# A change to a kernel

A Trainium2 kernel in raw Bass. Each change is traced through the code before it is run; then its result is given, and at the end why.

## The inputs

From the reference program:

~~~python
kernel_name = 'mk_gnn_preln_d1_gnn_r8_646952'
_drawn_inputs = setup_inputs
def setup_inputs(seed: int=0):
    np.random.seed(seed)
    _w = jnp.asarray
    def _rec_inputs():
        import jax
        import jax.numpy as jnp
        _gk = jax.random.key(seed)
        x = -0.000202 + 1 * jax.random.normal(jax.random.fold_in(_gk, 1), (12500, 64), jnp.float32)
        src = jax.random.randint(jax.random.fold_in(_gk, 2), (200000,), 0, 12500, jnp.int32)
        dst = jax.random.randint(jax.random.fold_in(_gk, 3), (200000,), 0, 12500, jnp.int32)
        _o = jnp.argsort(dst, stable=True)
        src = src[_o]
        dst = dst[_o]
        edge_attr_64 = -8.16379e-05 + 0.999858 * jax.random.normal(jax.random.fold_in(_gk, 12), (200000, 64), jnp.float32)
        return (x, src, dst, edge_attr_64)
    x, src, dst, edge_attr_64 = _rec_inputs()
    def _L0_gnn_setup():
        import jax, jax.numpy as jnp
        import numpy as np
        N_NODES = 12500
        N_EDGES = 200000
        IN_SIZE = 64
        OUT_SIZE = 64
        N_HEADS = 2
        NEG_SLOPE = 0.2
        BN_EPS = 1e-05
        key = jax.random.key(seed)
        ks = jax.random.split(key, 8)
        atom = jax.random.normal(ks[0], (N_NODES, IN_SIZE), dtype=jnp.float32)
        bond = jax.random.normal(ks[1], (N_EDGES, IN_SIZE), dtype=jnp.float32)
        W = jax.random.normal(ks[2], (IN_SIZE, OUT_SIZE * N_HEADS), dtype=jnp.float32) * 0.1
        attn_l = jax.random.normal(ks[3], (N_HEADS, OUT_SIZE), dtype=jnp.float32) * 0.1
        attn_r = jax.random.normal(ks[4], (N_HEADS, OUT_SIZE), dtype=jnp.float32) * 0.1
        bn_gamma = jnp.ones((OUT_SIZE,), dtype=jnp.float32)
        bn_beta = jnp.zeros((OUT_SIZE,), dtype=jnp.float32)
        src = jax.random.randint(ks[5], (N_EDGES,), 0, N_NODES, dtype=jnp.int32)
        dst = jax.random.randint(ks[6], (N_EDGES,), 0, N_NODES, dtype=jnp.int32)
        return {'atom': atom, 'bond': bond, 'W': W, 'attn_l': attn_l, 'attn_r': attn_r, 'bn_gamma': bn_gamma, 'bn_beta': bn_beta, 'src': src, 'dst': dst}
    _L0_gnn_all = _L0_gnn_setup()
    _L0_gnn_in = {k: v for k, v in _L0_gnn_all.items() if k in ('W', 'attn_l', 'attn_r', 'bn_gamma', 'bn_beta')}
    del _L0_gnn_all
    return {'x': x, 'src': src, 'dst': dst, 'edge_attr_64': edge_attr_64, 'L0_gnn_W': _L0_gnn_in['W'], 'L0_gnn_attn_l': _L0_gnn_in['attn_l'], 'L0_gnn_attn_r': _L0_gnn_in['attn_r'], 'L0_gnn_bn_gamma': _L0_gnn_in['bn_gamma'], 'L0_gnn_bn_beta': _L0_gnn_in['bn_beta']}
def setup_inputs(seed=0):
    import zlib
    import numpy as np
    out = dict(_drawn_inputs(seed))
    spreads = {'L0_gnn_bn_gamma': (1.0, 0.2), 'L0_gnn_bn_beta': (0.0, 0.1)}
    factors = {}
    for name, (base, spread) in spreads.items():
        noise = np.random.default_rng([zlib.crc32(name.encode()), seed]).standard_normal(out[name].shape)
        drawn = base * np.exp(spread * noise) if base else spread * noise
        out[name] = jnp.asarray(drawn.astype(out[name].dtype))
    for name, factor in factors.items():
        out[name] = (out[name] * factor).astype(out[name].dtype)
    return out
~~~

## The kernel

This version passes the check below. Parts that the changes do not touch are left out, as marked.

~~~python
import concourse.bass as bass
from concourse import mybir
from contextlib import ExitStack
N, E, F, H = 12500, 200000, 64, 2
P = 128
EPP = 2
GROUP = P * EPP
WIN = 32
CG = 16
CT = CG * EPP
NQ = 4
GQ, TQ = CG // NQ, CT // NQ
RAW = 2
LEAD = 5
CHUNK = CG * GROUP
OC = P // CG
NCH = -(-E // CHUNK)
NGR = -(-E // GROUP)
NGP = NCH * CG
RP = 112
RG = NGP // RP
assert RP * RG == NGP
FULL = E // GROUP
TAIL = E - FULL * GROUP
assert FULL + 1 == NGR
FH = F + H
NB4 = 4
NOG = -(-NCH // OC)
OWC = H * OC * NB4
EPAD = NGP * GROUP
NACC = N + WIN
NP_, NB = 125, 100
assert NP_ * NB == N
PS = (0, 112, 125)
EW_ROWS = 12512
F1 = F + 1
BIG = 1.0e37
NEG_SLOPE, LN_EPS, BN_EPS = 0.2, 1e-5, 1e-5
BP = 96
GT = 125
SROW = H + H * (F + 1)
assert E % GT == 0 and N % GT == 0
NR = 2
ZBL = NP_ * NR
NZ = N // ZBL
assert NZ * ZBL == N
LAG = 2
BN6 = 6
PRE = NZ - 6
NH = N // EPP
ROW_BUFS = 4
ROW_FIRST = NCH - 1
BATCH = 16
BATCHES = (3, 2)
ROW_SPAN, ROW_SHARE = 8, 5
COL_G = 12
COL_FIRST = NCH
COL_BUFS = 4
COL_BATCH = 32
COL_BATCHES = (6, 1)
COL_ROUND = sum(COL_BATCHES)
def col_tiles(c):
    if c < COL_FIRST:
        return []
    return [(j, COL_G) for j in range(1 if c % 4 == 1 or c == NCH - 1 else EPP)]
def cols_upto(c):
    return sum(len(col_tiles(i)) for i in range(c + 1))
def col_batches_upto(c):
    n = cols_upto(c) * P // COL_BATCH
    return n - n // COL_ROUND, n // COL_ROUND
def row_tiles(c):
    if c < ROW_FIRST:
        return []
    if c == NCH - 1:
        return [(0, NGR - 1 - c * CG)]
    m = c - ROW_FIRST
    return [(EPP - 1, CG - 1)] if (m + 1) * ROW_SHARE // ROW_SPAN > m * ROW_SHARE // ROW_SPAN else []
ROW_CHUNKS = [c for c in range(NCH) if row_tiles(c)]
def rows_of_tile(c, j, g):
    return min(P, E - (c * CG + g) * GROUP - j * P)
def rows_due(n):
    return sum(rows_of_tile(c, *row_tiles(c)[0]) for c in ROW_CHUNKS[n % ROW_BUFS:n + 1:ROW_BUFS])
ZIN = NZ - 1
def z_upto(c):
    return max(0, min(c - LAG + 1 + 2 * (c == NCH - 1), ZIN))
def gnn_kernel(nc, x, src, dst, ea, w_l, gb_l, src_l, src_q, src_c, dst_l, dst_pad, dst_n, dst_r, base_l, base_q, base_o, ea_t, out):
    f32, i32, u8 = mybir.dt.float32, mybir.dt.int32, mybir.dt.uint8
    ALU, ACT, AX = mybir.AluOpType, mybir.ActivationFunctionType, mybir.AxisListType
    def view(ap, dims, off=0):
        return bass.AP(ap.tensor, ap.offset + off, [list(ap.ap[0])] + [list(d) for d in dims])
    with ExitStack() as ctx:
        def sb(name, shape, dt=f32):
            return ctx.enter_context(nc.sbuf_tensor(name, shape, dt))
        def sem(name):
            return ctx.enter_context(nc.semaphore(name))
        h_tab = nc.dram_tensor("h_tab", (N, FH), f32, kind="Internal").ap()
        er_tab = nc.dram_tensor("er_tab", ((EW_ROWS + WIN) * H,), f32, kind="Internal").ap()
        hT_tab = nc.dram_tensor("hT_tab", (F, N), f32, kind="Internal").ap()
        state_tab = nc.dram_tensor("state_tab", (N, SROW), f32, kind="Internal").ap()
        acc = sb("acc", [P, H, NACC])
        accf = acc[:, :, :].rearrange("p h n -> p (h n)")
        GS, ES, BS = CT * FH, CT * F1, CG // 2 * GROUP
        XR = GS + ES + BS
        work = sb("work", [P, XR + NZ * NR * F])
        assert XR <= NZ * NR * F and (NCH - 1) % 2 == 0 and EPP * NH == N
        gat = [view(work[:, :], [[CG * FH, EPP], [FH, CG], [1, FH]], i * XR) for i in range(2)]
        edge = [view(work[:, :], [[CG * F1, EPP], [F1, CG], [1, F1]], i * XR + GS) for i in range(2)]
        bt = [view(work[:, :], [[GROUP, CG // 2], [1, GROUP]], i * XR + GS + ES) for i in range(2)]
        xres = view(work[:, :], [[NR * F, NZ], [1, NR * F]], XR)
        zT = view(accf, [[NP_, NZ], [1, NP_]])
        Z_IN = NZ - 5
        HALF = F // H
        CP = P - HALF
        hT_cols = view(acc[CP:P, 0, :], [[NACC, H], [1, N]])
        onehot = sb("onehot", [P, CT, WIN])
        scaled = sb("scaled", [P, CT, H, WIN])
        ohT_i = sb("ohT_i", [P, NB4, GROUP], i32)
        ohT = ohT_i[:, :, :].bitcast(f32)
        srcI = sb("srcI", [P, NCH, EPP, CG], i32)
        rel_i = sb("rel_i", [P, NCH, EPP, CG], i32)
        rel = rel_i[:, :, :, :].bitcast(f32)
        er_run = sb("er_run", [P, NOG, WIN, H])
        er_idx = sb("er_idx", [P, NOG], i32)
        er_all = sb("er_all", [P, NOG * OWC])
        er_st = sb("er_st", [P, NB4, H, CG])
        own = sb("own", [P, NB4, CG])
        elh = sb("elh", [P, 2, EPP, H, CG])
        offs = sb("offs", [P, P], i32)
        coffs, coffs_t, coffs_u = (sb(n, [P, EPP * P], i32) for n in ("coffs", "coffs_t", "coffs_u"))
        row_tile = sb("row_tile", [P, ROW_BUFS, FH])
        cols = sb("cols", [P, COL_BUFS, H, P])
        col_w = sb("col_w", [P, H, H, CG])
        raw_mv = sb("raw_mv", [P, 2, EPP, CG])
        ident = sb("ident", [P, P])
        ones = sb("ones", [P, P])
        iota_i = sb("iota_i", [P, WIN], i32)
        part_i = sb("part_i", [P, 1], i32)
        part = sb("part", [P, 1])
        zero1 = sb("zero1", [P, 1])
        wlr = sb("wlr", [P, 2 * H])
        wlr2 = sb("wlr2", [P, EPP * 2 * H])
        wpair = sb("wpair", [P, CG // 2, H, CG])
        wb = sb("wb", [P, H, F])
        flag = sb("flag", [P, 1], i32)[BP:BP + 1]
        flag_n = sb("flag_n", [P, 2])[BP:BP + 1]
        wz = sb("wz", [F1, H, F1])
        gb = sb("gb", [P, 2])
        R2 = H * CG
        s_low = sb("s_low", [R2, GROUP])
        sdif = sb("sdif", [R2, GROUP])
        pT = sb("pT", [R2, GROUP])
        drow_i = sb("drow_i", [R2, GROUP + 2], i32)
        pen = sb("pen", [R2, GROUP + 1])
        pen_first = sb("pen_first", [R2, GROUP])
        pen_last = sb("pen_last", [R2, GROUP])
        lanes = sb("lanes", [P, max(3 * GROUP, NGP)])
        scans = lanes[0:R2, 0:2 * GROUP]
        fw, bw = scans[:, 0:GROUP], scans[:, GROUP:2 * GROUP]
        mx = lanes[0:R2, 2 * GROUP:3 * GROUP]
        bases = lanes[BP:BP + 1, 0:NGP].bitcast(i32)
        TAILC, HEADC, CONNF, LINKF, CONNB, LINKB = range(6)
        ends = sb("ends", [R2, 6, R2])
        rows = sb("rows", [R2, 6, R2])
        tail_in = sb("tail_in", [1, H, CG + 1])
        head_in = sb("head_in", [1, H, CG + 1])
        carry = sb("carry", [R2, 2, R2])
        cin, cout = (carry[0:1, i, :].rearrange("p (h g) -> p h g", h=H) for i in range(2))
        cc = sb("cc", [R2, 2, R2])
        fmax = sb("fmax", [1, H, 1])
        fdif = sb("fdif", [1, H])
        fexp = sb("fexp", [1, H])
        rden = sb("rden", [P, NR, H])
        zw = sb("zw", [P, NR, H, F])
        zn = sb("zn", [P, 2, NR, F])
        stats = sb("stats", [P, NZ * BN6 + 3])
        raw_stats = sb("raw_stats", [P, 2])
        pre = stats[:, PRE * BN6:PRE * BN6 + 3]
        fold = sb("fold", [P, 2, P])
        eps1 = sb("eps1", [P, 1])
        col = sb("col", [P, 9])
        BOTH, MU, AVG, DEV, VAR, STD, SCALE, SHIFT = (slice(a, b) for a, b in ((0, 2), (2, 3), (3, 4), (4, 5), (5, 6), (6, 7),
                                                                              (7, 8), (8, 9)))
        xln = view(accf, [[F, NB], [1, F]])
        tln = view(accf, [[F, NB], [1, F]], NB * F)
        GW = GROUP + 1
        hrow = view(accf, [[FH, NB], [1, FH]], 2 * NB * F)
        o = 2 * NB * F + NB * FH
        drw_i = view(accf, [[GW, RG], [1, GW]], o).bitcast(i32)
        taken = [o + RG * GW]
        def lend(*dims):
            size = 1
            for d in dims:
                size *= d
            taken[0] += size
            assert taken[0] <= H * NACC
            step_, ap = size, []
            for d in dims:
                step_ //= d
                ap.append([step_, d])
            return view(accf, ap, taken[0] - size)
        zrow = lend((EW_ROWS + WIN - N) * H)[0:1]
        wall, wtmp = lend(3, H * F), lend(H * F)
        Wd, alb, arb = (wall[:, i, :] for i in range(3))
        wB = lend(H, P)[0:F]
        odd = view(accf, [[GROUP, RG], [1, GROUP]], NB * F)[0:RP]
        assert RG * GROUP <= NB * F
        odd_n, wide = lend(2), lend(RG)
        ln_a, ln_b, er = lend(NB), lend(NB), lend(NB, H)
        g_mean, g_var = raw_mv[:, 0], raw_mv[:, 1]
        base_b, base_4 = lend(NGP).bitcast(i32), lend(NCH, NB4).bitcast(i32)
        prod = view(scaled[:, :, :, :], [[CG * F, EPP], [F, CG], [1, F]])
        due = lend(3, NCH - LAG)[BP:BP + 1]
        due_all = lend(NCH - LAG).bitcast(i32)
        due_i = due_all[BP:BP + 1]
        CLEAR = [(taken[0], H * NACC), (0, NB * F), (NB * F, 2 * NB * F), (2 * NB * F, taken[0])]
        given = [0]
        def piece(*dims):
            size = 1
            for d in dims:
                size *= d
            given[0] += size
            assert given[0] <= XR
            step_, ap = size, []
            for d in dims:
                step_ //= d
                ap.append([step_, d])
            return view(work[:, :], ap, given[0] - size)[0:GT]
# ... lines 228 to 233 left out
        pt = [ctx.enter_context(nc.psum_tensor(f"pt{i}", [P, 512], f32)) for i in range(2)]
        p_s = ctx.enter_context(nc.psum_tensor("p_s", [P, 512], f32))
        p_m = ctx.enter_context(nc.psum_tensor("p_m", [P, 512], f32))
        p_r = ctx.enter_context(nc.psum_tensor("p_r", [P, 512], f32))
        p_q = ctx.enter_context(nc.psum_tensor("p_q", [P, 512], f32))
        po = [ctx.enter_context(nc.psum_tensor(f"po{i}", [P, 512], f32)) for i in range(2)]
        sT_ps = p_s[0:R2, 0:GROUP]
        p_e = p_m[:, 0:H * CT].rearrange("p (h j g) -> p h j g", h=H, j=EPP)
        fb_ps = p_m[0:F1, 64:64 + H]
        tgt = p_m[:, 128:128 + NCH * NB4]
        iota = p_m[:, 512 - WIN:512]
        sL = p_r[0:R2, 0:GROUP]
        drow = p_r[0:R2, 0:GROUP + 2]
        mx_ps = p_r[0:R2, GROUP:2 * GROUP]
        odd_ps = p_r[:, 0:1]
        ln_m, ln_r = p_r[:, 0:NB], p_r[:, NB:2 * NB]
# ... lines 250 to 252 left out
        QS = [(0, 24), (24, 48), (48, 72), (72, 100)]
        TURN = [(0, 2)] + [(b, b + 4) for b in range(2, NZ, 4)]
        assert TURN[-1][1] == NZ
        AFF = [(0, 2), (2, 6), (6, 10), (10, 18), (18, 26), (26, 38), (38, NZ)]
        OUT = [(0, 2), (2, 6), (6, 14), (14, 22), (22, 30), (30, 38), (38, 46), (46, NZ)]
# ... lines 258 to 310 left out
        v_steps = sem("v_steps")
# ... lines 312 to 369 left out
        def base_regs(c, g0, g1, which=mybir.EngineType.DVE):
            return list(nc.values_load_multi_w_load_instructions(
                bases[0:1, c * CG + g0:c * CG + g1], engines=[which], min_val=0, max_val=N,
                skip_runtime_bounds_check_because="bases was clamped to [0, N] when it was made")[1])
        def groups_in(c):
            return min(CG, NGR - c * CG)
        def sums_of(c):
            if c < NCH - 1:
                return [(0, 8), (8, CG)]
            return [(g, min(g + 4, groups_in(c))) for g in range(0, groups_in(c), 4)]
        def sum_home(c, g):
            if c < NCH - 1:
                return po[g // 8], (g % 8) * H * WIN
            return (po[0], po[1], pt[1], p_s)[g // 4], (g % 4) * H * WIN
        SUMS = 2 * (NCH - 1) + len(sums_of(NCH - 1))
        def tiles_of(c, k):
            return [(j, g) for g in range(k * GQ, (k + 1) * GQ) for j in range(EPP)
                    if (c * CG + g) * GROUP + j * P < E
                    and (j, g) not in row_tiles(c) + col_tiles(c)]
        def far_regs(c, o0, o1):
            return nc.values_load_multi_w_load_instructions(
                offs[c:c + 1, o0:o1], engines=[mybir.EngineType.SP], min_val=0, max_val=(N - 1) * FH * 4,
                skip_runtime_bounds_check_because="src and dst hold numbers of nodes")[1]
        col_batches = [(c, j, r0) for c in range(NCH) for j, g in col_tiles(c) for r0 in range(0, P, COL_BATCH)]
        assert len(col_batches) <= COL_ROUND * (NCH - COL_FIRST)
        def col_regs(c, o0, o1, which):
            return nc.values_load_multi_w_load_instructions(
                coffs[c:c + 1, o0:o1], engines=[which], min_val=0, max_val=N - 1,
                skip_runtime_bounds_check_because="src and dst hold numbers of nodes")[1]
        h_bytes = h_tab.rearrange("n f -> (n f)").bitcast(u8)
        def gathers_upto(c, k):
            return sum(len(tiles_of(i, k)) for i in range(c % 2, c + 1, 2))
        def if_flag(eng, which):
            eng.wait_ge(flag_ok, 1)
            r = nc.values_load(flag, engines=[which], min_val=0, max_val=1)
            return eng.If(r != 0)
        def z_bank(b):
            return {NZ - 4: po[0], NZ - 3: pt[0], NZ - 1: po[0]}.get(b, p_q)
        assert z_upto(NCH - 2) == NZ - 4
        def z_turned(b):
            return z_bank(b)[:, NR * H * F1:NR * H * F1 + NP_]
        def z_seen(c):
            return list(range(z_upto(c - 2), z_upto(c - 1)))
        HT = [(i, min(i + 4, NB // EPP)) for i in range(0, NB // EPP, 4)]
        HT_OF = [[n for n, (i, _) in enumerate(HT) if b0 <= i * EPP < b1] for b0, b1 in QS]
        assert all(EPP * HT[n][1] <= b1 for ns, (_, b1) in zip(HT_OF, QS) for n in ns)
        def hT(n):
            if n % 4 < 2:
                return view(onehot[:, :, :], [[NP_, 4], [1, NP_]], (n % 2) * 4 * P)
            return view(cols[:, :, :, :], [[NP_, 4], [1, NP_]], (n % 2) * 4 * P)
        def ht_bank(n):
            return view(pt[n % 2][:, :], [[NP_, 4], [1, NP_]])
        ENG = mybir.EngineType
# ... lines 423 to 425 left out
        def _(sp):
# ... lines 427 to 429 left out
            def load_bond(c):
                if c >= 2:
                    sp.wait_ge(bond_turned, NQ * (c - 1))
                    sp.wait_ge(bond_scored, c - 1)
                sp.dma_start(bt[c % 2], ea_t[c]).then_inc(bt_in[c % 2], 16)
            def load_dst(c):
                if c >= 1:
                    sp.wait_ge(er_added, c)
                sp.dma_start(ohT_i[:, :, :].rearrange("p b e -> p (b e)"), dst_n[c]).then_inc(near_in, 16)
                if c >= 1:
                    sp.wait_ge(drow_free, c)
                sp.dma_start(drow_i[:, :], dst_r[c]).then_inc(drow_in, 16)
            load_bond(0)
            sp.dma_start(bases[:, :], base_l.rearrange("(p e) -> p e", p=1)).then_inc(bases_in, 16)
            sp.dma_start(base_b, bass.AP(base_l.tensor, 0, [[0, P], [1, NGP]])).then_inc(base_in, 16)
            for a in range(CG // NB4):
                sp.dma_start(base_4[a * WIN:(a + 1) * WIN].rearrange("p c b -> p (c b)"),
# ... lines 447 to 468 left out
            def load_rows(c, part):
                b0 = sum(BATCHES) * (c - ROW_FIRST + 1) + part * BATCHES[0]
                for n, r0 in batches[b0:b0 + BATCHES[part]]:
                    if n >= ROW_BUFS:
                        sp.wait_ge(e_ok, NQ * (ROW_CHUNKS[n - ROW_BUFS] + 1))
                    for p, r in enumerate(far_regs(ROW_CHUNKS[n], r0, r0 + BATCH), r0):
                        sp.dma_start(row_tile[p:p + 1, n % ROW_BUFS, :].bitcast(u8),
                                     h_bytes[bass.ds(r, FH * 4)].rearrange("(o f) -> o f", o=1)
                                     ).then_inc(rows_in[n % ROW_BUFS], 16)
# ... lines 478 to 524 left out
        def _(pool):
# ... lines 526 to 564 left out
            def keep_step_late(c, at):
                last = c == NCH - 1
                if at == 1:
                    pool.wait_ge(sums_made, 2 * (c - 1))
                elif at == (13 if last else 17):
                    pool.wait_ge(p_turned, c - (c == LEAD or last))
                elif last and at == 22:
                    pool.wait_ge(sums_made, 2 * c)
            def gather(c, k):
                q = c % 2
                if c >= 2:
                    pool.wait_ge(e_ok, NQ * (c - 2) + k + 1)
                for n, (j, g) in enumerate(tiles_of(c, k), EPP * GQ * k):
                    keep_step(c, n)
                    row = gat[q][:, j, g, 0:F] if c < RAW else gat[q][:, j, g, :]
                    pool.indirect_dma_start(out=row, out_offset=None, in_=x if c < RAW else h_tab,
                                            in_offset=bass.IndirectOffsetOnAxis(ap=srcI[:, c, j, g:g + 1], axis=0)
                                            ).then_inc(gat_in[q][k], 16)
# ... lines 583 to 590 left out
            for q in range(NOG):
                n = min(P, NGP - q * P)
                pool.indirect_dma_start(out=er_run[0:n, q].rearrange("p n h -> p (n h)"), out_offset=None, in_=er_runs,
                                        in_offset=bass.IndirectOffsetOnAxis(ap=er_idx[0:n, q:q + 1], axis=0)
# ... lines 595 to 602 left out
                def wait_for(producer, count):
                    pool.wait_ge(producer, count)
                    pool.sem_clear(producer)
# ... lines 606 to 625 left out
        def _(act):
# ... lines 627 to 632 left out
            def square(i):
                b0, b1 = QS[i]
                act.wait_ge(ln_centred, i + 1)
                nc.scalar.activation(xln[0:NP_, b0:b1], tln[0:NP_, b0:b1], ACT.Square).then_inc(ln_squared, 1)
            def root(i):
                b0, b1 = QS[i]
                act.wait_ge(ln_var, i + 1)
                nc.scalar.activation(ln_b[0:NP_, b0:b1], ln_a[0:NP_, b0:b1], ACT.Sqrt).then_inc(ln_root, 1)
            def evacuate(n):
                act.wait_ge(hT_made, n + 1)
                if n >= 4:
                    act.wait_ge(er_rounds, n - 3)
                    act.wait_ge(hT_out[n % 4], 32 * (n // 4))
                w = HT[n][1] - HT[n][0]
                nc.scalar.activation(hT(n)[:, 0:w, :], ht_bank(n)[:, 0:w, :], ACT.Copy).then_inc(hT_ok, 1)
            def keep_h(i):
                b0, b1 = QS[i]
                act.wait_ge(h_ok, i + 1)
                nc.scalar.activation(hrow[0:NP_, b0:b1, 0:F], xln[0:NP_, b0:b1], ACT.Copy).then_inc(hrow_ok, 1)
            def raw_squares(c):
                act.wait_ge(raw_centred, c + 1)
                nc.scalar.activation(prod, gat[c][:, :, :, 0:F], ACT.Square).then_inc(raw_squared, 1)
            def raw_roots(c):
                act.wait_ge(raw_var, c + 1)
                nc.scalar.activation(g_var, g_var, ACT.Sqrt).then_inc(raw_root, 1)
# ... lines 658 to 687 left out
            def z_keep(b, turned, kept):
                act.wait_ge(turned, b + 1)
                nc.scalar.activation(zT[:, b, :], z_turned(b), ACT.Copy).then_inc(kept, 1)
            def z_keep_halves(b):
                act.wait_ge(zT_made, b + 1)
                for r in range(NR):
                    kept = nc.scalar.activation(acc[0:F, r, b * NP_:(b + 1) * NP_], z_turned(b)[r * F:(r + 1) * F], ACT.Copy)
                kept.then_inc(zT_ok, 1)
            def load_cols(c):
                b0 = COL_ROUND * (c - COL_FIRST + 2)
                for cc, j, r0 in col_batches[b0:b0 + COL_BATCHES[0]]:
                    n = cols_upto(cc - 1) + j
                    if n >= COL_BUFS:
                        act.wait_ge(cols_read, n - COL_BUFS + 1)
                    for i, r in enumerate(col_regs(cc, j * P + r0, j * P + r0 + COL_BATCH, ENG.Activation), r0):
                        copied = nc.scalar.activation(view(cols[0:HALF, n % COL_BUFS, 0, i:i + 1], [[P, H]]),
                                                      view(acc[CP:P, 0, bass.ds(r, 1)], [[NACC, H]]), ACT.Copy)
                    copied.then_inc(cols_ok, 1)
# ... lines 706 to 723 left out
            def root_table():
                act.wait_ge(open_all, NCH)
                nc.scalar.activation(fexp[:, 0:1], ones[0:1, 0:1], ACT.Sqrt).then_inc(root_warm, 1)
            def closing():
                chunk(NCH - 1)
                for b in range(NZ - 3, NZ):
                    if b == NZ - 1:
                        root_table()
                        act.wait_ge(last_read, 1)
                    z_keep(b, zT_made, zT_ok)
# ... lines 734 to 759 left out
        def _(pe):
            mm = nc.tensor.matmul
            def z_block(b, made, kept):
                before = [a for a in range(b) if z_bank(a) is z_bank(b)]
                if before:
                    pe.wait_ge(kept, before[-1] + 1)
                for r in range(NR):
                    for hd in range(H):
                        c0 = (r * H + hd) * F1
                        m = mm(z_bank(b)[0:NP_, c0:c0 + F1], view(acc[0:F1, hd, 0:1], [[NR, NP_]], b * ZBL + r),
                               wz[:, hd, :], start=True, stop=True)
                m.then_inc(made, 1)
            def z_turn(b, read, turned):
                pe.wait_ge(read, b + 1)
                nc.tensor.transpose(z_turned(b), zn[0:NP_, b % 2].rearrange("p r f -> p (r f)"), ident[0:NP_, 0:NP_]
                                    ).then_inc(turned, 1)
# ... lines 776 to 788 left out
            def er_of(n):
                pe.wait_ge(hT_ok, n + 1)
                for i in range(*HT[n]):
                    m = mm(p_s[0:NP_, i * EPP * 2 * H:(i + 1) * EPP * 2 * H], hT(n)[:, i - HT[n][0], :], wlr2[:, :],
                           start=True, stop=True)
                m.then_inc(er_rounds, 1)
# ... lines 795 to 819 left out
            def bond_scores(c):
                if c:
                    pe.wait_ge(scores_ok, c)
                for i in range(CG // 2):
                    m = mm(sT_ps, wpair[:, i, :, :].rearrange("p h g -> p (h g)"), bt[c % 2][:, i, :],
                           start=(i == 0), stop=False, skip_group_check=True)
                m.then_inc(bond_scored, 1)
            def col_scores(c):
                for j, g in col_tiles(c):
                    for i in range(H):
                        m = mm(sT_ps[:, j * P:(j + 1) * P], col_w[0:HALF, i, :, :].rearrange("p h g -> p (h g)"),
                               cols[0:HALF, (cols_upto(c - 1) + j) % COL_BUFS, i, :], start=False, stop=False,
                               skip_group_check=True)
                    m.then_inc(cols_read, 1)
            def own_turn():
                pe.wait_ge(own_in, 16 * NOG)
                for q in range(NOG):
                    n, cs = min(P, NGP - q * P), min(OC, NCH - q * OC)
                    for a in range(CG // NB4):
                        for hd in range(H):
                            c0 = q * OWC + hd * OC * NB4
                            m = mm(po[0][a * WIN:(a + 1) * WIN, c0:c0 + cs * NB4], er_run[0:n, q, :, hd],
                                   view(ident[0:n, :], [[CG, cs], [1, NB4]], a * NB4), start=True, stop=True)
                m.then_inc(own_turned, 1)
            def near_scores(c):
                pe.wait_ge(near_ok, c + 1)
                for b in range(NB4):
                    m = mm(sT_ps, er_st[:, b, :, :].rearrange("p h g -> p (h g)"), ohT[:, b, :], start=False, stop=False,
                           skip_group_check=True)
                m.then_inc(er_added, 1)
            def far_scores(c):
                pe.wait_ge(elh_ok, NQ * (c + 1))
                for j in range(EPP):
                    m = mm(sT_ps[:, j * P:(j + 1) * P], elh[:, c % 2, j, :, :].rearrange("p h g -> p (h g)"), ident[:, :],
                           start=False, stop=True, skip_group_check=True)
                m.then_inc(scores_made, 1)
# ... lines 856 to 870 left out
            def chunk(c):
# ... lines 872 to 890 left out
                for j in range(EPP):
                    m = nc.tensor.transpose(p_e[:, :, j, :], pT[:, j * P:(j + 1) * P], ident[0:R2, 0:R2])
                m.then_inc(p_turned, 1)
                if RAW <= c + 1 < NCH:
# ... lines 895 to 926 left out
            def closing():
                chunk(NCH - 2)
                chunk(NCH - 1)
                pe.wait_ge(sums_added, SUMS)
                z_block(NZ - 1, z_made, zT_ok)
                z_turn(NZ - 2, z_ok, zT_made)
                z_turn(NZ - 1, z_ok, zT_made)
# ... lines 934 to 970 left out
        def _(dve):
            v = nc.vector
            done = [v_steps, 0]
            def step(ins):
                done[1] += 1
                ins.then_inc(done[0], 1)
                dve.wait_ge(done[0], done[1])
            def also(ins):
                done[1] += 1
                ins.then_inc(done[0], 1)
            def signal(s):
                dve.sem_inc(s, 1)
# ... lines 983 to 989 left out
            step(v.memset(col_w[:, :, :, :], 0.0))
            step(v.memset(ends[:, :, :], 0.0))
            step(v.memset(carry[:, :, :], 0.0))
            for r in range(CG // NB4):
                step(v.memset(view(own[r * WIN:(r + 1) * WIN, 0, :], [[CG + 1, NB4]], r * NB4), 1.0))
            step(v.memset(wz[:, :, :], 0.0))
            step(v.memset(eps1[:, :], BN_EPS))
            step(v.memset(pre[:, 0:1], float(PRE * NP_)))
            step(v.memset(tail_in[:, :, 0:1], -BIG))
            step(v.memset(head_in[:, :, CG:CG + 1], -BIG))
            for q in range(2):
                step(v.memset(edge[q][:, :, :, F:F1], 1.0))
            def rows_of(c, k):
                q, g0, g1 = c % 2, GQ * k, GQ * (k + 1)
                if k < NQ - 1 or not row_tiles(c):
                    return [(gat[q][:, :, g0:g1, :], slice(0, EPP), g0, g1)]
                n = ROW_CHUNKS.index(c) % ROW_BUFS
                if c == NCH - 1:
                    g = row_tiles(c)[0][1]
                    return [(gat[q][:, :, g0:g, :], slice(0, EPP), g0, g),
                            (row_tile[:, n:n + 1, :].unsqueeze(2), slice(0, 1), g, g + 1)]
                return [(gat[q][:, 0:1, g0:g1, :], slice(0, 1), g0, g1),
                        (gat[q][:, 1:2, g0:g1 - 1, :], slice(1, 2), g0, g1 - 1),
                        (row_tile[:, n:n + 1, :].unsqueeze(2), slice(1, 2), g1 - 1, g1)]
# ... lines 1014 to 1035 left out
            def centred(c):
                h = gat[c][:, :, :, 0:F]
                for k in range(NQ):
                    dve.wait_ge(gat_in[c][k], 16 * gathers_upto(c, k))
                step(v.tensor_reduce(g_mean, h, AX.X, ALU.add))
                step(v.tensor_scalar(far_m, g_mean, 1.0 / F, None, ALU.mult))
                step(v.tensor_tensor(h, h, view(far_m, per_row), ALU.subtract))
                signal(raw_centred)
            def normalised(c):
                h = gat[c][:, :, :, 0:F]
                dve.wait_ge(raw_squared, c + 1)
                step(v.tensor_reduce(g_var, prod, AX.X, ALU.add))
                step(v.tensor_scalar(g_var, g_var, 1.0 / F, LN_EPS, ALU.mult, ALU.add))
                signal(raw_var)
                dve.wait_ge(raw_root, c + 1)
                step(v.reciprocal(far_r, g_var))
                step(v.scalar_tensor_tensor(h, h, 0.0, view(far_r, per_row), ALU.max, ALU.mult))
            def scored(c):
                h = gat[c][:, :, :, 0:F]
                for hd in range(H):
                    step(v.tensor_tensor(prod, h, view(wb_ps[:, hd * F:(hd + 1) * F], [[0, EPP], [0, CG], [1, F]]),
                                         ALU.mult))
                    step(v.tensor_reduce(gat[c][:, :, :, F + hd], prod, AX.X, ALU.add))
            def centre(i):
                b0, b1 = QS[i]
                dve.wait_ge(x_in[i], 32)
                step(v.tensor_reduce(ln_a[0:NP_, b0:b1], xln[0:NP_, b0:b1], AX.X, ALU.add))
                step(v.tensor_scalar(ln_m[0:NP_, b0:b1], ln_a[0:NP_, b0:b1], 1.0 / F, None, ALU.mult))
                step(v.tensor_tensor(tln[0:NP_, b0:b1], xln[0:NP_, b0:b1],
                                     view(ln_m[0:NP_, b0:b1], [[1, b1 - b0], [0, F]]), ALU.subtract))
                signal(ln_centred)
            def variance(i):
                b0, b1 = QS[i]
                dve.wait_ge(ln_squared, i + 1)
                step(v.tensor_reduce(ln_a[0:NP_, b0:b1], xln[0:NP_, b0:b1], AX.X, ALU.add))
                step(v.tensor_scalar(ln_a[0:NP_, b0:b1], ln_a[0:NP_, b0:b1], 1.0 / F, LN_EPS, ALU.mult, ALU.add))
                signal(ln_var)
            def normed(i):
                b0, b1 = QS[i]
                dve.wait_ge(ln_root, i + 1)
                step(v.reciprocal(ln_r[0:NP_, b0:b1], ln_b[0:NP_, b0:b1]))
                step(v.scalar_tensor_tensor(xln[0:NP_, b0:b1], tln[0:NP_, b0:b1], 0.0,
                                            view(ln_r[0:NP_, b0:b1], [[1, b1 - b0], [0, F]]), ALU.max, ALU.mult))
                signal(h_ok)
            centre(0)
# ... lines 1081 to 1135 left out
            def penalties(c):
                dve.wait_ge(drow_in, 16 * (c + 1))
                step(v.tensor_copy(drow, drow_i[:, :]))
                v.tensor_tensor(pen[:, :], drow_i[:, 1:GROUP + 2], drow[:, 0:GROUP + 1], ALU.not_equal).then_inc(drow_free, 1)
                own = drow[:, 1:GROUP + 1]
                also(v.tensor_scalar(pen_first[:, :], own, drow[:, 1:2], -BIG, ALU.not_equal, ALU.mult))
                also(v.tensor_scalar(pen_last[:, :], own, drow[:, GROUP:GROUP + 1], -BIG, ALU.not_equal, ALU.mult))
                also(v.tensor_scalar(ends[:, LINKF, 0:1], drow[:, GROUP:GROUP + 1], drow[:, 0:1], -BIG,
                                     ALU.not_equal, ALU.mult))
                step(v.tensor_scalar(ends[:, LINKB, 0:1], drow[:, 1:2], drow[:, GROUP + 1:GROUP + 2], -BIG,
                                     ALU.not_equal, ALU.mult))
                dve.wait_ge(drow_free, c + 1)
                step(v.tensor_scalar(pen[:, :], pen[:, :], -BIG, None, ALU.mult))
                step(v.tensor_copy(view(ends[:, CONNF, :], [[(CONNB - CONNF) * R2, 2], [1, 1]]), view(pen[:, :], [[GROUP, 2], [1, 1]])))
            def make_onehot(c):
                step(v.tensor_tensor(onehot[:, :, :], view(iota, [[0, CT], [1, WIN]]),
                                     view(rel[:, c], [[1, CT], [0, WIN]]), ALU.is_equal))
            def make_near(c):
                dve.wait_ge(near_in, 16 * (c + 1))
                also(v.tensor_tensor(ohT, ohT_i[:, :, :], view(tgt[:, c * NB4:(c + 1) * NB4], [[1, NB4], [0, GROUP]]),
                                     ALU.is_equal))
                v.tensor_tensor(er_st[:, :, :, :], view(er_all[:, :], [[1, NB4], [OC * NB4, H], [0, CG]], c // OC * OWC + c % OC * NB4),
                                view(own[:, :, :], [[CG, NB4], [0, H], [1, CG]]), ALU.mult).then_inc(near_ok, 1)
# ... lines 1159 to 1167 left out
            step(v.tensor_tensor(due[:, 2, :], due[:, 0, :], due[:, 1, :], ALU.is_lt))
            step(v.tensor_reduce(flag_n[:, 1:2], due[:, 2, :], AX.X, ALU.max))
            step(v.tensor_tensor(flag, flag_n[:, 0:1], flag_n[:, 1:2], ALU.max))
            step(v.tensor_scalar(flag_n[:, 0:1], flag, float(N), None, ALU.mult))
            step(v.tensor_scalar(bases, bases, flag_n[:, 0:1], float(N), ALU.max, ALU.min))
            signal(flag_ok)
            signal(lent_free)
# ... lines 1175 to 1203 left out
            signal(coffs_ok)
            def z_block(b, made, read, turned):
                z = z_bank(b)[0:NP_, :]
                n, zb = zw[0:NP_], zn[0:NP_, b % 2]
                dve.wait_ge(made, b + 1)
                step(v.tensor_scalar(rden[0:NP_], view(z, [[H * F1, NR], [F1, H]], F), 1e-30, float(H), ALU.max, ALU.mult))
                step(v.reciprocal(rden[0:NP_], rden[0:NP_]))
                step(v.tensor_tensor(n, view(z, [[H * F1, NR], [F1, H], [1, F]]),
                                     view(rden[0:NP_, 0, :], [[H, NR], [1, H], [0, F]]), ALU.mult))
                if b >= 2:
                    dve.wait_ge(turned, b - 1)
                v.tensor_tensor(zb, n[:, :, 0, :], n[:, :, 1, :], ALU.add).then_inc(read, 1)
            def z_stat(b, kept):
                dve.wait_ge(kept, b + 1)
                at = b * BN6 + (3 if b >= PRE else 0)
                also(v.bn_stats(stats[:, at:at + BN6], zT[:, b, :]))
            def z_stat_halves(b):
                dve.wait_ge(zT_ok, b + 1)
                at = b * BN6 + (3 if b >= PRE else 0)
                for r in range(NR):
                    also(v.bn_stats(stats[r * F:(r + 1) * F, at:at + BN6], acc[0:F, r, b * NP_:(b + 1) * NP_]))
            def pre_stats():
                dve.wait_ge(done[0], done[1])
                step(v.bn_aggr(raw_stats[:, :], stats[:, 0:PRE * BN6]))
                also(v.tensor_copy(pre[:, 1:2], raw_stats[:, 0:1]))
                also(v.tensor_scalar(pre[:, 2:3], raw_stats[:, 1:2], float(PRE * NP_), None, ALU.mult))
            last_base = []
            def load_cols(c, i):
                if c == COL_FIRST - 2:
                    dve.wait_ge(cols_table_in, 32)
                b0 = COL_ROUND * (c - COL_FIRST + 2) + COL_BATCHES[0] + i
                for cc, j, r0 in col_batches[b0:b0 + 1]:
                    n = cols_upto(cc - 1) + j
                    if n >= COL_BUFS:
                        dve.wait_ge(cols_read, n - COL_BUFS + 1)
                    for i, r in enumerate(col_regs(cc, j * P + r0, j * P + r0 + COL_BATCH, ENG.DVE), r0):
                        copied = v.tensor_copy(view(cols[0:HALF, n % COL_BUFS, 0, i:i + 1], [[P, H]]),
                                               view(acc[CP:P, 0, bass.ds(r, 1)], [[NACC, H]]))
                    copied.then_inc(cols_dve_ok, 1)
            def chunk(c):
                last = c == NCH - 1
                if last:
                    base = last_base
                    z_block(NZ - 4, z_made, z_ok, zT_made)
                    make_e(c, NQ - 2)
                    make_e(c, NQ - 1)
                else:
                    if c >= RAW:
                        make_e(c, NQ - 1)
                    for b in z_seen(c):
                        z_block(b, z_made, z_ok, zT_made)
                    make_onehot(c)
                    base = base_regs(c, 0, 4)
                dve.wait_ge(scores_made, c + 1)
                step(v.tensor_scalar(s_low[:, :], sT_ps, NEG_SLOPE, None, ALU.mult))
                v.tensor_tensor(sL, sT_ps, s_low[:, :], ALU.max).then_inc(scores_ok, 1)
                dve.wait_ge(scores_ok, c + 1)
                also(v.tensor_tensor_scan(fw, pen[:, 0:GROUP], sL, -BIG, ALU.add, ALU.max))
                step(v.tensor_tensor_scan(view(bw, [[-1, GROUP]], GROUP - 1), view(pen[:, :], [[-1, GROUP]], GROUP),
                                          view(sL, [[-1, GROUP]], GROUP - 1), -BIG, ALU.add, ALU.max))
                step(v.tensor_copy(view(ends[:, TAILC, :], [[(HEADC - TAILC) * R2, 2], [1, 1]]),
                                   view(scans[:, :], [[1, 2], [1, 1]], GROUP - 1)))
                step(v.transpose(rows[:, :, :].rearrange("p i r -> p (i r)"), ends[:, :, :].rearrange("p i r -> p (i r)")))
                def rw(i, hd):
                    return rows[0:1, i, hd * CG:(hd + 1) * CG]
                for hd in range(H):
                    also(v.tensor_tensor_scan(tail_in[:, hd, 1:CG + 1], rw(LINKF, hd), rw(TAILC, hd),
                                              tail_in[:, hd, 0:1], ALU.add, ALU.max))
                    (step if hd else also)(v.tensor_tensor_scan(view(head_in[:, hd, :], [[-1, CG]], CG - 1),
                                              view(rw(LINKB, hd), [[-1, CG]], CG - 1),
                                              view(rw(HEADC, hd), [[-1, CG]], CG - 1), -BIG, ALU.add, ALU.max))
                also(v.tensor_tensor(cin, tail_in[:, :, 0:CG],
                                     rows[0:1, CONNF, :].rearrange("p (h g) -> p h g", h=H), ALU.add))
                step(v.tensor_tensor(cout, head_in[:, :, 1:CG + 1],
                                     rows[0:1, CONNB, :].rearrange("p (h g) -> p h g", h=H), ALU.add))
                step(v.tensor_tensor(fmax[:, :, :], cin[:, :, 0:1], head_in[:, :, 0:1], ALU.max))
                step(v.tensor_tensor(fdif[:, :], cin[:, :, 0], fmax[:, :, 0], ALU.subtract))
                signal(open_diff)
                also(v.transpose(cc[:, :, :].rearrange("p i r -> p (i r)"), carry[:, :, :].rearrange("p i r -> p (i r)")))
                step(v.tensor_tensor(mx_ps, fw, bw, ALU.max))
                step(v.scalar_tensor_tensor(mx_ps, pen_first[:, :], cc[:, 0, 0:1], mx_ps, ALU.add, ALU.max))
                step(v.scalar_tensor_tensor(mx[:, :], pen_last[:, :], cc[:, 1, 0:1], mx_ps, ALU.add, ALU.max))
                v.tensor_tensor(sdif[:, :], sL, mx[:, :], ALU.subtract).then_inc(diff_ok, 1)
                if last:
                    z_block(NZ - 3, z_made, z_ok, zT_made)
                else:
                    also(v.tensor_copy(tail_in[:, :, 0:1], tail_in[:, :, CG:CG + 1]))
                    base += base_regs(c, 4, 8)
                if RAW <= c + 1 < NCH:
                    make_e(c + 1, 0)
                if last:
                    z_stat(NZ - 5, zT_ok)
                dve.wait_ge(p_turned, c + 1)
                if c:
                    dve.wait_ge(sums_made, 2 * c)
                if last:
                    for g0, g1 in sums_of(c):
                        for j in range(EPP):
                            t0, n = j * CG + g0, g1 - g0
                            part_ok = v.tensor_tensor(scaled[:, t0:t0 + n, :, :], view(onehot[:, t0:t0 + n, :], [[WIN, n], [0, H], [1, WIN]]),
                                                      view(p_m[:, t0:t0 + 1], [[1, n], [CT, H], [0, WIN]]), ALU.mult)
                        part_ok.then_inc(scaled_ok, 1)
                    z_stat(NZ - 4, zT_ok)
                    z_stat(NZ - 3, zT_ok)
                else:
                    v.tensor_tensor(scaled[:, :, :, :], view(onehot[:, :, :], [[WIN, CT], [0, H], [1, WIN]]),
                                    view(p_m[:, 0:H * CT], [[1, CT], [CT, H], [0, WIN]]), ALU.mult).then_inc(scaled_ok, 1)
                    base += base_regs(c, 8, CG)
                if c + 1 < NCH:
                    make_near(c + 1)
                if c == NCH - 2:
                    dve.wait_ge(scaled_ok, c + 1)
                    make_onehot(c + 1)
                    z_block(NZ - 5, z_made, z_ok, zT_made)
                for b in z_seen(c) if not last else []:
                    z_stat_halves(b)
                if RAW <= c + 1 < NCH - 1:
                    make_e(c + 1, 1)
                if c + 1 < NCH:
                    penalties(c + 1)
                if c == 0:
                    dve.wait_ge(acc_zeroed, len(CLEAR))
                dve.wait_ge(open_all, c + 1)
                at = acc[0:F1, :, bass.ds(base[0], 1)]
                if c:
                    dve.wait_ge(sums_added, 2 * c)
                also(v.tensor_tensor(at, at, fb_ps.unsqueeze(2), ALU.mult))
                for i, (g0, g1) in enumerate(sums_of(c)):
                    dve.wait_ge(sums_made, 2 * c + i + 1)
                    for g in range(g0, g1):
                        at = acc[0:F1, :, bass.ds(base[g], WIN)]
                        bank, w0 = sum_home(c, g)
                        added = v.tensor_tensor(at, at, bank[0:F1, w0:w0 + H * WIN].rearrange("p (h w) -> p h w", h=H),
                                                ALU.add)
                        if i and g == g0:
                            added.wait_op(sums_added, 2 * c + i, "sem-ge")
                        else:
                            added.wait_op(done[0], done[1], "sem-ge")
                        if g + 1 < g1:
                            also(added)
                        else:
                            added.then_inc(sums_added, 1)
# ... lines 1346 to 1349 left out
            def closing():
                last_base[:] = base_regs(NCH - 1, 0, CG)
                pre_stats()
                chunk(NCH - 2)
                chunk(NCH - 1)
                z_block(NZ - 2, z_made, z_ok, zT_made)
                z_block(NZ - 1, z_made, z_ok, zT_made)
                z_stat(NZ - 2, zT_ok)
                dve.wait_ge(zT_made, NZ)
                v.bn_stats(stats[:, (NZ - 1) * BN6 + 3:NZ * BN6 + 3], z_turned(NZ - 1)).then_inc(last_read, 1)
# ... lines 1360 to 1364 left out
            with if_flag(dve, ENG.DVE):
                closing()
                def run(_):
                    dve.drain()
                run(v.memset(g_init[:, 0:H], -BIG))
                run(v.memset(g_init[:, H:SROW], 0.0))
                run(v.memset(g_e[:, F:F1], 1.0))
                signal(q_init)
                with dve.Fori(0, E // GT) as i:
# ... lines 1374 to 1377 left out
                    run(v.tensor_scalar(g_same, g_row, g_dstf, None, ALU.is_equal))
                    run(v.tensor_scalar(g_apart, g_row, g_dstf, -BIG, ALU.not_equal, ALU.mult))
                    dve.wait_ge(q_free, i + 1)
                    run(v.tensor_tensor(g_tmp, g_same, g_below, ALU.mult))
                    run(v.tensor_reduce(g_dup, g_tmp, AX.X, ALU.max))
                    run(v.scalar_tensor_tensor(g_to, g_dup, float(N), g_dstf, ALU.mult, ALU.add))
                    dve.wait_ge(q_h, i * 16 + 16)
# ... lines 1385 to 1390 left out
                    run(v.tensor_tensor(g_s, g_s, g_er, ALU.add))
                    run(v.scalar_tensor_tensor(g_s, g_s, NEG_SLOPE, g_s, ALU.mult, ALU.max))
                    for hd in range(H):
                        run(v.tensor_scalar(g_diag[:, hd, :], ident[0:GT, 0:GT], g_s[:, hd:hd + 1], None, ALU.mult))
                    signal(q_diag)
                    dve.wait_ge(q_scores, i + 1)
                    run(v.tensor_tensor(g_sb, p_s[0:GT, 0:H * GT].rearrange("p (h e) -> p h e", h=H),
                                        view(g_apart, [[0, H], [1, GT]]), ALU.add))
                    run(v.tensor_reduce(g_mx, g_sb, AX.X, ALU.max))
                    dve.wait_ge(q_old, i * 16 + 16)
                    run(v.tensor_tensor(g_mx, g_mx, g_old[:, 0:H], ALU.max))
                    run(v.tensor_tensor(g_dif[:, 0:H], g_s, g_mx, ALU.subtract))
                    run(v.tensor_tensor(g_dif[:, H:2 * H], g_old[:, 0:H], g_mx, ALU.subtract))
# ... lines 1404 to 1446 left out
            for n, (b0, b1) in enumerate(TURN):
                dve.wait_ge(z_back, n + 1)
                v.scalar_tensor_tensor(xres[0:NP_, b0:b1], view(out_banks[n % len(out_banks)][0:NP_, :],
                                                                [[NR * F, b1 - b0], [1, NR * F]]), 0.0,
                                       xres[0:NP_, b0:b1], ALU.max, ALU.add).then_inc(y_ok, 1)
_INS = ["x", "src", "dst", "edge_attr_64"]
def kernel(**inputs):
# ... lines 1454 to 1482 left out
    base_p = _np.full(NOG * P, N, _np.int32)
    base_p[:NGP] = lay["base_l"]
    lay["base_o"] = base_p.reshape(NOG, P).T * H
    lay["ea_t"] = ea_p.reshape(NCH, CG // 2, 2, GROUP, F).transpose(0, 2, 4, 1, 3).reshape(NCH, P, CG // 2, GROUP)
    nc = _bacc.Bacc("TRN2", target_bir_lowering=False, num_devices=1, dynamic_dma_scratch_size=4096)
    arrays, args = {}, []
    for name, given in [(n, inputs[n]) for n in _INS] + list(lay.items()):
        a = _np.ascontiguousarray(given)
        arrays[f"in_{name}"] = a
        args.append(nc.dram_tensor(f"in_{name}", a.shape, _mybir.dt.from_np(a.dtype), kind="ExternalInput").ap())
    args.append(nc.dram_tensor("out_0", (N, F), _mybir.dt.float32, kind="ExternalOutput").ap())
# ... lines 1494 to 1497 left out
~~~

## The check

Each version is built for the chip and then run in the instruction-level simulator with its race detector on. The run must end, and the outputs must be finite and agree with the reference within bounds. A version can fail by a data race, a semaphore race, a deadlock, NaN or inf, wrong values, a read of memory that it has not written, or a refusal by the build. The simulator fills memory that was never written with NaN and refuses most reads of bytes that still belong to an earlier tile. The race detector takes semaphore waits and drains, with what follows from them, as order. Queue order serves between TensorE's matmuls and transposes, except in the row-tile case below; on another engine it does not order a compute instruction's write after an earlier compute instruction's read, whatever the distance. It also counts as data races, when nothing orders them, two engines on one PSUM bank and 32-partition quadrant, reads included; two matmuls from different row tiles of one tiling mode into one bank and quadrant; and two Pool instructions in which different Q7 cores both read or both write the same 16 partitions, the cores being counted from each operand's start partition. A wait on an engine's compute instruction covers its earlier compute instructions. Most reads of SBUF or PSUM bytes last written under another tensor's name are refused, padding included.

## Change 1, to the kernel above

~~~diff
--- before.py
+++ after.py
@@ -153,13 +153,16 @@
         pen = sb("pen", [R2, GROUP + 1])
         pen_first = sb("pen_first", [R2, GROUP])
         pen_last = sb("pen_last", [R2, GROUP])
-        lanes = sb("lanes", [P, max(3 * GROUP, NGP)])
-        scans = lanes[0:R2, 0:2 * GROUP]
-        fw, bw = scans[:, 0:GROUP], scans[:, GROUP:2 * GROUP]
-        mx = lanes[0:R2, 2 * GROUP:3 * GROUP]
+        TAILC, CONNF, LINKF, CONNB, LINKB, HEADC = range(6)
+        ENDS0 = GROUP
+        HEAD0 = ENDS0 + HEADC * R2
+        MX0 = HEAD0 + GROUP
+        lanes = sb("lanes", [P, max(MX0 + GROUP, NGP)])
+        fw = lanes[0:R2, ENDS0 - GROUP + 1:ENDS0 + 1]
+        bw = lanes[0:R2, HEAD0:HEAD0 + GROUP]
+        mx = lanes[0:R2, MX0:MX0 + GROUP]
+        ends = lanes[0:R2, ENDS0:ENDS0 + 6 * R2].rearrange("p (i r) -> p i r", i=6)
         bases = lanes[BP:BP + 1, 0:NGP].bitcast(i32)
-        TAILC, HEADC, CONNF, LINKF, CONNB, LINKB = range(6)
-        ends = sb("ends", [R2, 6, R2])
         rows = sb("rows", [R2, 6, R2])
         tail_in = sb("tail_in", [1, H, CG + 1])
         head_in = sb("head_in", [1, H, CG + 1])
@@ -1258,11 +1261,9 @@
                 step(v.tensor_scalar(s_low[:, :], sT_ps, NEG_SLOPE, None, ALU.mult))
                 v.tensor_tensor(sL, sT_ps, s_low[:, :], ALU.max).then_inc(scores_ok, 1)
                 dve.wait_ge(scores_ok, c + 1)
-                also(v.tensor_tensor_scan(fw, pen[:, 0:GROUP], sL, -BIG, ALU.add, ALU.max))
+                step(v.tensor_tensor_scan(fw, pen[:, 0:GROUP], sL, -BIG, ALU.add, ALU.max))
                 step(v.tensor_tensor_scan(view(bw, [[-1, GROUP]], GROUP - 1), view(pen[:, :], [[-1, GROUP]], GROUP),
-                                          view(sL, [[-1, GROUP]], GROUP - 1), -BIG, ALU.add, ALU.max))
-                step(v.tensor_copy(view(ends[:, TAILC, :], [[(HEADC - TAILC) * R2, 2], [1, 1]]),
-                                   view(scans[:, :], [[1, 2], [1, 1]], GROUP - 1)))
+                                          view(fw, [[-1, GROUP]], GROUP - 1), -BIG, ALU.add, ALU.max))
                 step(v.transpose(rows[:, :, :].rearrange("p i r -> p (i r)"), ends[:, :, :].rearrange("p i r -> p (i r)")))
                 def rw(i, hd):
                     return rows[0:1, i, hd * CG:(hd + 1) * CG]
@@ -1276,12 +1277,11 @@
                                      rows[0:1, CONNF, :].rearrange("p (h g) -> p h g", h=H), ALU.add))
                 step(v.tensor_tensor(cout, head_in[:, :, 1:CG + 1],
                                      rows[0:1, CONNB, :].rearrange("p (h g) -> p h g", h=H), ALU.add))
+                also(v.transpose(cc[:, :, :].rearrange("p i r -> p (i r)"), carry[:, :, :].rearrange("p i r -> p (i r)")))
                 step(v.tensor_tensor(fmax[:, :, :], cin[:, :, 0:1], head_in[:, :, 0:1], ALU.max))
                 step(v.tensor_tensor(fdif[:, :], cin[:, :, 0], fmax[:, :, 0], ALU.subtract))
                 signal(open_diff)
-                also(v.transpose(cc[:, :, :].rearrange("p i r -> p (i r)"), carry[:, :, :].rearrange("p i r -> p (i r)")))
-                step(v.tensor_tensor(mx_ps, fw, bw, ALU.max))
-                step(v.scalar_tensor_tensor(mx_ps, pen_first[:, :], cc[:, 0, 0:1], mx_ps, ALU.add, ALU.max))
+                step(v.scalar_tensor_tensor(mx_ps, pen_first[:, :], cc[:, 0, 0:1], bw, ALU.add, ALU.max))
                 step(v.scalar_tensor_tensor(mx[:, :], pen_last[:, :], cc[:, 1, 0:1], mx_ps, ALU.add, ALU.max))
                 v.tensor_tensor(sdif[:, :], sL, mx[:, :], ALU.subtract).then_inc(diff_ok, 1)
                 if last:
~~~

### Trace

1. The diff, in order.
 - The constants `TAILC, CONNF, LINKF, CONNB, LINKB, HEADC` are renumbered 0 to 5.
 - `lanes` is resized. `fw`, `bw`, `mx` and `ends` become windows of it, and `scans` and the separate tensor `ends` go.
 - The forward scan turns from `also` to `step`. The backward scan takes `fw` as data instead of `sL`.
 - The copy of the scan ends into `ends` is removed.
 - The `cc` transpose moves before `fmax`.
 - `max(fw, bw)` into `mx_ps` is removed, and the first `scalar_tensor_tensor` takes `bw` as its last operand.
 - No semaphore is added.

2. Addresses. R2 = 32 and GROUP = 256. CHUNK = 4096, so NCH = 49 and NGP = 784.
 - ENDS0 = 256, HEAD0 = 256 + 160 = 416, MX0 = 672, and the width is max(928, 784) = 928.
 - `fw` is columns 1..256, `bw` 416..671, `mx` 672..927, `ends` 256..447.
 - Inside `ends`: TAILC starts at 256, CONNF 288, LINKF 320, CONNB 352, LINKB 384, HEADC 416.
 - So `fw[255]` is column 256, which is `ends[:, TAILC, 0]`, and `bw[0]` is column 416, which is `ends[:, HEADC, 0]`. Both values that the removed copy wrote are therefore in place.

3. Does a scan overwrite a link or connection value? `penalties` writes columns 320 and 384, and through `view(ends[:, CONNF, :], [[(CONNB - CONNF) * R2, 2], [1, 1]])` columns 288 and 288 + 64 = 352, which is CONNB. `fw` stops at 256 and `bw` begins at 416, so all four survive. The difference CONNB - CONNF was 2 before and is 2 now.

4. `bw` also fills columns 417..447, which used to hold zeros. The transpose moves 32x32 blocks, so in the HEADC block row 0 of `rows` receives column 416 of the 32 partitions, and rows 1..31 receive the rest. The printed readers are `rw`, which takes `rows[0:1, i, ...]`, and the two `rows[0:1, CONN...]` reads. Only row 0 is consumed.

5. Is every byte that the transpose reads written? `step(v.memset(ends[:, :, :], 0.0))` covers columns 256..447 of partitions 0..31, now under the name `lanes`, and all later writers use the same tensor. Columns 257..287 stay zero from it. `penalties` runs for chunk c+1 inside chunk c. The call for chunk 0 is not in the printed lines, but its place is unaltered.

6. `bases` is `lanes[BP:BP + 1, 0:NGP]`, on partition 96. The startup memset of `ends` may run while the DMA into `bases` is in flight, over equal columns 256..447. The partitions are 0..31 against 96, so no byte is shared. Likewise `base_regs` reads partition 96 while scans write 0..31.

7. Is the backward recurrence still right? Forward: fw[i] = max(fw[i-1] + pen[i], s[i]), the running maximum in a segment. Backward, from i = 255 with pen[256]: bw[i] = max(bw[i+1] + pen[i+1], fw[i]).
 - Take a segment at 10..13 with scores 3, 7, 2, 5: fw is 3, 7, 7, 7. At 13, pen[14] = -1e37 kills the incoming state and bw = 7. At 12, 11 and 10, pen is 0 and bw stays 7.
 - Thus bw is the whole segment's maximum in the row, equal to the former max(fw, bw).
 - At i = 0 the old bw[0] was the suffix maximum from the segment's start in the row, also the whole maximum. HEADC is unchanged.
 - The initial value gives at least -2e37, finite in fp32. Additions with pen = 0 are exact, so results are bit-equal.

8. Order of the new read of `fw`. The Trainium skill (VectorE page) warns that the per-instruction drain does not make a same-engine read after write safe. Here `step(v.tensor_tensor_scan(fw, ...))` increments `v_steps` and waits for the full count before the backward scan starts. The backward scan is itself a `step`, so the transpose sees columns 256 and 416 finished. The copy's removal takes away one wait, but its producer waits remain.

9. Order of writes after reads, c to c+1. `fw` is read by the backward scan and, at column 256, by the transpose, both `step`. `bw` is read by the transpose and by the first `scalar_tensor_tensor`, both `step`. `mx` is read by the `sdif` subtraction, which increments `diff_ok`. Later `step` waits in `penalties(c + 1)` cover it as an earlier Vector instruction. At c = 48 no next scan follows.

10. The moved transpose. It reads `carry`. `cin` is `also` and `cout` is `step`, and the wait after `cout` covers both. It writes `cc`, last read by the previous chunk's two `scalar_tensor_tensor` steps. It is followed by `step(... fmax ...)`, whose wait counts the `also` increment, so `cc` is complete before `cc[:, 0, 0:1]` is used. `signal(open_diff)` still follows the `fdif` step.

11. `mx_ps` is columns 256..511 of `p_r`, and `drow` spans 0..257, so columns 256 and 257 overlap. The first write to `mx_ps` is now the `scalar_tensor_tensor`. The `drow` readers were covered in `penalties`, by the LINKB `step` and the `drow_free` wait. The next `drow` write follows the `step` that reads `mx_ps`. The Vector engine wrote the bank in the same period before, so no new engine meets it.

12. Operand legality. The backward scan has two SBUF inputs, `pen` and `fw`, both starting at partition 0: one quadrant. `pen_first`, `cc` and `bw` start at 0 too, and the output is fp32 PSUM. `view(fw, [[-1, GROUP]], GROUP - 1)` starts at column 256 and ends at 1; the output view of `bw` runs 671 to 416. Column 1 is byte 4, aligned for fp32. `ends` as a slice rearranged with i=6 has 192 = 6 x 32 columns, contiguous, so the later `p i r -> p (i r)` merges back.

13. Space. `lanes` grows by 144 x 4 = 576 bytes per partition, while the dropped `ends` frees 768. The total falls. The only printed uses of `scans` were in the removed or replaced lines. Left-out lines (parts of `chunk`, `er_table`, `keep_step`, `kernel`, `make_e` and `turn`) are not judged.

14. Weighing. No fault was found. The riskiest new access is the aliasing of `ends` with both scans, closed by `HEAD0 = ENDS0 + HEADC * R2` and the renumbering that puts HEADC last. The new read of `fw` is closed by its `step`. The forecast is that the version should pass with the same values.

Verdict before the run: it passes the check (chance of passing: 94 in 100).

### Result

The version passed the check.

## Why change 1 passed

A near version failed with a data race:

~~~text
RaceCondition: Single-core race (core 0)
READ(cc) without proper synchronization with prior op WRITE(cc) which is DVE instruction #167, but this READ is only synchronized with DVE instructions through #166.
Prior Instruction I-12018 : DVE StreamTranspose out=[dt.float32@cc_set:[[64, 32], [1, 64]]] in=[dt.float32@carry_set:[[64, 32], [1, 64]]]  update:S[v_steps]++1
[cut]
~~~

From that version to this one:

~~~diff
--- before.py
+++ after.py
@@ -1278,8 +1278,8 @@
                 step(v.tensor_tensor(cout, head_in[:, :, 1:CG + 1],
                                      rows[0:1, CONNB, :].rearrange("p (h g) -> p h g", h=H), ALU.add))
+                also(v.transpose(cc[:, :, :].rearrange("p i r -> p (i r)"), carry[:, :, :].rearrange("p i r -> p (i r)")))
                 step(v.tensor_tensor(fmax[:, :, :], cin[:, :, 0:1], head_in[:, :, 0:1], ALU.max))
                 step(v.tensor_tensor(fdif[:, :], cin[:, :, 0], fmax[:, :, 0], ALU.subtract))
                 signal(open_diff)
-                also(v.transpose(cc[:, :, :].rearrange("p i r -> p (i r)"), carry[:, :, :].rearrange("p i r -> p (i r)")))
                 step(v.scalar_tensor_tensor(mx_ps, pen_first[:, :], cc[:, 0, 0:1], bw, ALU.add, ALU.max))
                 step(v.scalar_tensor_tensor(mx[:, :], pen_last[:, :], cc[:, 1, 0:1], mx_ps, ALU.add, ALU.max))
~~~

The easiest place to break is `cc`. Its transpose is issued with `also`, which increments `v_steps` but does not wait. The old `step(v.tensor_tensor(mx_ps, fw, bw, ALU.max))` stood between it and the read of `cc[:, 0, 0:1]`, and that `step` supplied the wait. The change removes this instruction.

The near version left the transpose directly before `step(v.scalar_tensor_tensor(mx_ps, pen_first[:, :], cc[:, 0, 0:1], bw, ALU.add, ALU.max))`. Its message says the write of `cc` is DVE instruction #167 while the read is synchronized only through #166. #166 is likely the `fdif` step, whose wait was the last before the transpose. The reader is not named, but it is likely that first `scalar_tensor_tensor`, since the second follows a `step` whose wait counts the transpose.

In this version the transpose stands before `fmax`. The `fmax` step waits for a `v_steps` count that includes the transpose, and `fdif` waits again. Its input `carry` is complete, because the `cout` step's wait covers `cin` too.

The rule, that queue order on the Vector engine does not order a read after a write, is shown by the message. The Trainium skill's VectorE page says the same of the chip: the drain does not make a same-engine read after write safe, and a `[P,1]` operand was read stale.

The trace in hindsight. The forecast was right. Step 10 decided it: it sees that `fmax`'s wait "counts the `also` increment, so `cc` is complete" before the first reader. The near version's race confirms that this placement matters. It does not list the wait lost with the removed maximum, though its conclusion holds without that. Step 14 ranked another place as the riskiest access; the printed near failure was at `cc`. The clean run settles, for the simulator, the doubt in step 5 about the unprinted first `penalties` call and the one in step 13 about left-out lines. The run settles nothing about the chip.

To carry over. When a change removes a Vector instruction wrapped in `step`, check which earlier `also` results relied on its wait, and find the wait that now stands between each such write and its first reader.
